# A change to a kernel

A Trainium2 kernel in raw Bass. Each change is traced through the code before it is run; then its result is given, and at the end why.

## The inputs

From the reference program:

~~~python
kernel_name = 'mk_gnn_preln_d1_gnn_r8_719f78'
~~~

The reference program's inputs, by name, type and shape:

~~~text
x: float32 [12500, 128]
src: int32 [212500]
dst: int32 [212500]
edge_attr_128: float32 [212500, 128]
edge_weight1: float32 [212500, 1]
L0_gnn_Wq: float32 [128, 128]
L0_gnn_bq: float32 [128]
L0_gnn_Wk: float32 [128, 128]
L0_gnn_bk: float32 [128]
L0_gnn_Wv: float32 [128, 128]
L0_gnn_bv: float32 [128]
L0_gnn_Wo: float32 [128, 128]
L0_gnn_bo: float32 [128]
L0_gnn_lam: float32 []
~~~

## The kernel

This version passes the check below. Parts that the changes do not touch are left out, as marked.

~~~python
import itertools
from contextlib import ExitStack
import concourse.bass as bass
from concourse import mybir
ALU = mybir.AluOpType
ACT = mybir.ActivationFunctionType
AX_X = mybir.AxisListType.X
F32 = mybir.dt.float32
I32 = mybir.dt.int32
BF16 = mybir.dt.bfloat16
P = 128
N, E, F = 12500, 212500, 128
H, D = 8, 16
SCALE = 1.0 / D ** 0.5
EPS = 1e-5
SLOPE = 0.1
NT = -(-N // P)
NPAD = P * NT
HALF = NT // 14
NSTEP = NT // HALF
NCH = -(-E // (P * P))
T = NCH * P
EPAD = P * T
SUP = 16
NSUP = P // SUP
GRP = 4
NG = SUP // GRP
QUAD = 4
RING = 2 * NG
RST = 4
A = 3
CH = A * H
W1 = P + 1
ROW = 3 * CH
BIG = 2.0 ** 100
NN = NT + 1
NCOL = NCH * NSUP
NQUAD = NCOL // QUAD
NGRP = NCOL * NG
LB = 11
NB = NN // LB
NEARLY = 7
NBUF = 5
BUF = tuple(m % NBUF for m in range(NB))
PLACED = NEARLY * LB - 1
TINY = 2.0 ** -63
WIDE = (HALF,) * (NSTEP - 1) + (5, HALF - 5)
FROM = tuple(sum(WIDE[:k]) for k in range(len(WIDE)))
assert NCOL >= NN and NB * LB == NN and NB % 2 and NCOL % QUAD == 0 and SUP * H == P
def need(eng, sem, n):
    if not isinstance(n, int) or n > 0:
        eng.wait_ge(sem, n)
def gnn_kernel(nc, x, idx, dst_rows, dst_prev, dst_first, tile_first, ea, dist, wqvT, bqv, wkT, bk, woT, bo, lam,
               ident_in, iota_in, ramp_in, node_in, heads_in, out):
    q_tab = nc.dram_tensor("q_tab", (NPAD + P, F), F32, kind="Internal").ap()
    near_tab = nc.dram_tensor("near_tab", (NSUP, NCH, SUP, P), BF16, kind="Internal").ap()
    v_tab = nc.dram_tensor("v_tab", (NPAD, F), F32, kind="Internal").ap()
    pa_tab = nc.dram_tensor("pa_tab", (P, NCH, (A + 1) * W1), F32, kind="Internal").ap()
    state = nc.dram_tensor("state", (EPAD, ROW), F32, kind="Internal").ap()
# ... lines 60 to 64 left out
    with ExitStack() as ctx:
        def sb(name, shape, dt=F32):
            return ctx.enter_context(nc.sbuf_tensor(name, shape, dt))
        def sem(name):
            return ctx.enter_context(nc.semaphore(name))
# ... lines 70 to 100 left out
        def count(dve, m):
            dve.wait_ge(rows_in[BUF[m]], 16 * LB * (BUF[:m].count(BUF[m]) + 1))
            need(dve, rows_used, m)
            nc.vector.tensor_tensor(le[:, :, :], rows_i[:, BUF[m], :].rearrange("p (l i) -> p l i", i=P),
                                    nid[:, m * LB:(m + 1) * LB].unsqueeze(2).to_broadcast([P, LB, P]), ALU.is_le
                                    ).then_inc(le_ready, 1)
            dve.wait_ge(le_ready, m + 1)
            nc.vector.tensor_reduce(cnt[:, m * LB:(m + 1) * LB], le[:, :, :], AX_X, ALU.add).then_inc(rows_used, 1)
        def fetch_rows(pool, m, tile_i):
            if BUF[m] in BUF[:m]:
                pool.wait_ge(rows_used, max(k for k in range(m) if BUF[k] == BUF[m]) + 1)
            pool.sem_inc(rows_turns, 1)
            for j in range(LB):
                pool.indirect_dma_start(out=rows_i[:, BUF[m], j * P:(j + 1) * P], out_offset=None, in_=dst_rows,
                                        in_offset=bass.IndirectOffsetOnAxis(
                                            ap=tile_i[:, m * LB + j:m * LB + j + 1], axis=0)
                                        ).then_inc(rows_in[BUF[m]], 16)
        def fetch_sources(pool, q, g):
            for j in range(GRP):
                r = (NG * q + g) % RING
                pool.indirect_dma_start(out=qsrc[:, r, j, :], out_offset=None, in_=q_tab,
                                        in_offset=bass.IndirectOffsetOnAxis(
                                            ap=idx_sb[:, q, g * GRP + j:g * GRP + j + 1], axis=0)
                                        ).then_inc(q_in[r], 16)
        def fetch_results(pool, k):
            for j in range(WIDE[k]):
                at = FROM[k] + j + 1
                pool.indirect_dma_start(out=st[:, k % RST, j, :], out_offset=None, in_=state,
                                        in_offset=bass.IndirectOffsetOnAxis(ap=last_i[:, at:at + 1], axis=0)
                                        ).then_inc(st_in[k % RST], 16)
        block = ctx.enter_context(nc.Block())
# ... lines 132 to 134 left out
def node_pass(nc, env):
# ... lines 136 to 143 left out
    NLOAD = 9
    PARTS = (range(0, HALF // 2 + 1), range(HALF // 2 + 1, HALF))
    with ExitStack() as ctx:
        def sb(name, shape, dt=F32):
            return ctx.enter_context(nc.sbuf_tensor(name, shape, dt))
        def psum(name, shape):
            return ctx.enter_context(nc.psum_tensor(name, shape, F32))
# ... lines 151 to 183 left out
        at_f = sb("at_f", [P, 3])
        pa = sb("pa", [P, NCH, 2, W1])
        pen = pa[:, :, 0, 1:W1]
        att = pa[:, :, 1, 1:W1]
        bits = rows_i[:, 0:2, :].rearrange("p b n -> p (b n)").bitcast(BF16)
        at_row = bits[:, 0:T].rearrange("p (c n) -> p c n", n=P)
# ... lines 190 to 192 left out
        def by_chunk(tile):
            return tile.rearrange("p (c i) -> p c i", i=P)
# ... lines 195 to 233 left out
        def _(sp):
            def load(k, b):
                need(sp, stat_step, k - 1)
                sp.dma_start(xs[:, bass.ds(k * HALF, HALF), :].rearrange("p t f -> p (t f)"),
                             x_v[:, bass.ds(k * HALF * F, HALF * F)]).then_inc(x_in[b], 16)
            def store(k, b):
                sp.wait_ge(qv_copied, 2 * k + 2)
                sp.dma_start(q_v[:, bass.ds(k * HALF * F, HALF * F)], qs[:, b, :, :]).then_inc(q_out[b], 16)
                sp.dma_start(v_v[:, bass.ds(k * HALF * F, HALF * F)], vs[:, b, :, :]).then_inc(v_out[b], 16)
            sp.dma_start(first_i[:, :], dst_first.rearrange("o (p c) -> (o p) c", c=NCH)).then_inc(first_in, 16)
            sp.dma_start(ramp[:, :], env["ramp_in"].to_broadcast([P, P])).then_inc(first_in, 16)
# ... lines 245 to 264 left out
            sp.wait_ge(near_ready, 1)
            for a in range(NSUP):
                sp.dma_start(near_tab.rearrange("a c m i -> a m c i")[a], near[a * SUP:(a + 1) * SUP, :, :]
                             ).then_inc(near_out, 16)
        @block.scalar
        def _(act):
# ... lines 271 to 279 left out
            def spread(k, b):
                act.wait_ge(mv_ready, k + 1)
                nc.scalar.activation(sd[:, bass.ds(k * HALF, HALF)], mv[:, b, :, 1], ACT.Sqrt,
                                     bias=eps_sb[:, 0:1]).then_inc(sd_ready, 1)
            def norm_relu(k, b):
                act.wait_ge(nmr_ready, k + 1)
                for j in range(HALF):
                    n = bass.ds(k * HALF + j, 1)
                    h = nc.scalar.activation(hb[:, b, j, :], xs[:, n, :].rearrange("p o f -> p (o f)"), ACT.Relu,
                                             bias=nmr[:, n], scale=rstd[:, n])
                h.then_inc(h_ready, 1)
            def copy_turned(k, b):
                act.wait_ge(hT_ready, k + 1)
                need(act, qv_ready, 2 * k - 2)
                nc.scalar.copy(hT[:, b, :, :], hT_ps[:, b, 0:HALF, :]).then_inc(hT_copied, 1)
            act.wait_ge(made, 1)
            spread(0, 0)
# ... lines 297 to 303 left out
            def pair(w):
                copy_turned(2 * w - 1, 1)
                spread(2 * w + 2, 0)
                norm_relu(2 * w + 1, 1)
                copy_turned(2 * w, 0)
                spread(2 * w + 3, 1)
                norm_relu(2 * w + 2, 0)
# ... lines 311 to 318 left out
            for a in range(A - 1):
                act.dma_start(pa_tab[:, :, a * W1:(a + 1) * W1], pa[:, :, 0, :]).then_inc(pa_out, 16)
            act.wait_ge(clipped_ready, 1)
            nc.scalar.activation(clipped[:, :], clipped[:, :], ACT.Ln).then_inc(ln_ready, 1)
            act.wait_ge(ln_ready, 1)
            nc.scalar.activation(power[:, :], clipped[:, :], ACT.Exp, scale=lam_sb[:, 0:1]).then_inc(power_ready, 1)
            act.wait_ge(pa_ready, 1)
            act.dma_start(pa_tab[:, :, (A - 1) * W1:], pa[:, :, :, :].rearrange("p c k i -> p c (k i)")
                          ).then_inc(pa_out, 16)
        @block.tensor
        def _(pe):
            def turn(k, b):
                pe.wait_ge(h_ready, k + 1)
                need(pe, hT_copied, k - 1)
                for j in range(HALF):
                    t = nc.tensor.transpose(hT_ps[:, b, j, :], hb[:, b, j, :], ident[:, :])
                t.then_inc(hT_ready, 1)
            def project(k, b):
                pe.wait_ge(hT_copied, k + 1)
                for part, tiles in enumerate(PARTS):
                    need(pe, qv_copied, 2 * k - 1 + part)
                    for j in tiles:
                        m = nc.tensor.matmul(qv_ps[:, j, :], hT[:, b, j, :], wqv_sb[:, :], start=True, stop=True)
                    m.then_inc(qv_ready, 1)
# ... lines 343 to 360 left out
        def _(pool):
            nc.gpsimd.memset(pa[:, :, 0, 0:1], -BIG).then_inc(pa_heads, 1)
            nc.gpsimd.memset(pa[:, :, 1, 0:1], 0.0).then_inc(pa_heads, 1)
            pool.wait_ge(tiles_ready, 2)
            for m in range(NEARLY):
                fetch_rows(pool, m, tile_i)
        @block.vector
        def _(dve):
# ... lines 369 to 373 left out
                def against(n, tile):
                    return ramp[:, 0:n].unsqueeze(1).to_broadcast([P, NCH, n]), tile.unsqueeze(2).to_broadcast([P, NCH, n])
# ... lines 376 to 390 left out
            def take_tiles():
                dve.wait_ge(tiles_counted, 1)
                nc.vector.tensor_scalar(tile_f[:, :], tiles_ps, -1.0, 0.0, ALU.add, ALU.max).then_inc(tiles_ready, 1)
                dve.wait_ge(tiles_ready, 1)
                nc.vector.tensor_copy(tile_i[:, :], tile_f[:, :]).then_inc(tiles_ready, 1)
            def normalise(k, b):
                dve.wait_ge(sd_ready, k + 1)
                n = bass.ds(k * HALF, HALF)
                nc.vector.reciprocal(rstd[:, n], sd[:, n]).then_inc(rstd_ready, 1)
                dve.wait_ge(rstd_ready, k + 1)
                nc.vector.scalar_tensor_tensor(out=nmr[:, n], in0=mv[:, b, :, 0], scalar=-1.0, in1=rstd[:, n],
                                               op0=ALU.mult, op1=ALU.mult).then_inc(nmr_ready, 1)
            def node_stats(k, w, b):
                dve.wait_ge(x_in[b], 16 * (w + 1))
                for j in range(HALF):
                    s = nc.vector.bn_stats(stats[:, b, j, :],
                                           xs[:, bass.ds(k * HALF + j, 1), :].rearrange("p o f -> p (o f)"))
                s.then_inc(stat_step, 1)
                dve.wait_ge(stat_step, k + 1)
                need(dve, nmr_ready, k - 1)
                dve.sem_inc(dve_turns, 1)
                for j in range(HALF):
                    a = nc.vector.bn_aggr(mv[:, b, j, :], stats[:, b, j, :])
                a.then_inc(mv_ready, 1)
            def take_qv(k, w, b):
                need(dve, q_out[b], 16 * w)
                need(dve, v_out[b], 16 * w)
                for part, tiles in enumerate(PARTS):
                    dve.wait_ge(qv_ready, 2 * k + 1 + part)
                    j0, j1 = tiles[0], tiles[-1] + 1
                    for o, c0 in ((qs, 0), (vs, F)):
                        c = nc.vector.tensor_tensor(o[:, b, j0:j1, :], qv_ps[:, j0:j1, c0:c0 + F],
                                                    bqv_sb[:, None, c0:c0 + F].to_broadcast([P, j1 - j0, F]),
                                                    ALU.add)
                    c.then_inc(qv_copied, 1)
            def pair(w, ahead):
                for b in range(2):
                    k = 2 * w + b
                    if ahead > b:
                        node_stats(k + 3, w + 1 + b, 1 - b)
                    if ahead >= b:
                        normalise(k + 2, b)
                    take_qv(k, w, b)
            def marks():
# ... lines 435 to 438 left out
                dve.wait_ge(step, 3)
                nc.vector.tensor_scalar(pen, by_chunk(same[:, :]), -1.0, BIG, ALU.add, ALU.mult).then_inc(pen_ready, 1)
                nc.vector.tensor_tensor(near[:, :, :], by_chunk(dst_i[:, 0, :]),
                                        dst_i[:, 0, ::P].unsqueeze(2).to_broadcast([P, NCH, P]), ALU.subtract
                                        ).then_inc(near_ready, 1)
                dve.wait_ge(dist_in, 16)
                dve.wait_ge(pen_ready, 1)
                nc.vector.tensor_scalar(keep[:, :], dist_sb[:, :], TINY, lam0[:, 0:1], ALU.is_ge, ALU.max
                                        ).then_inc(step, 1)
                dve.wait_ge(step, 4)
                nc.vector.tensor_scalar(clipped[:, :], dist_sb[:, :], TINY, None, ALU.max).then_inc(clipped_ready, 1)
                nc.vector.tensor_tensor(mine, dst_i[:, 0, :], nfirst[:, 1:2].to_broadcast([P, T]), ALU.is_equal
                                        ).then_inc(step, 1)
# ... lines 452 to 458 left out
                dve.wait_ge(step, 9)
                nc.vector.scalar_tensor_tensor(out=whole_pen[:, :], in0=nfirst[:, 2:3], scalar=BIG, in1=cont_pen[:, :],
                                               op0=ALU.mult, op1=ALU.add).then_inc(step, 1)
                nc.vector.tensor_copy(at_i[:, 0:1], nfirst[:, 3:4]).then_inc(step, 1)
                dve.wait_ge(step, 11)
                nc.vector.tensor_scalar(at_i[:, 1:2], at_i[:, 0:1], P - 1, None, ALU.bitwise_and).then_inc(step, 1)
                dve.wait_ge(step, 12)
                nc.vector.tensor_copy(at_f[:, 0:1], at_i[:, 1:2]).then_inc(step, 1)
                dve.wait_ge(step, 13)
                nc.vector.tensor_tensor(at_f[:, 1:2], nfirst[:, 3:4], at_f[:, 0:1], ALU.subtract).then_inc(step, 1)
                nc.vector.scalar_tensor_tensor(out=at_f[:, 2:3], in0=at_f[:, 0:1], scalar=float(SUP),
                                               in1=nid[:, NCOL:NCOL + 1], op0=ALU.mult, op1=ALU.add).then_inc(step, 1)
                dve.wait_ge(step, 15)
                nc.vector.scalar_tensor_tensor(out=at_f[:, 0:1], in0=at_f[:, 1:2], scalar=float(P), in1=at_f[:, 2:3],
                                               op0=ALU.mult, op1=ALU.add).then_inc(step, 1)
                dve.wait_ge(step, 16)
                nc.vector.tensor_copy(fix_i[:, :], at_f[:, 0:1]).then_inc(step, 1)
            mark_tiles()
            node_stats(0, 0, 0)
            take_tiles()
            node_stats(1, 0, 1)
            normalise(0, 0)
            node_stats(2, 1, 0)
            normalise(1, 1)
            dve.wait_ge(consts, 16 * NLOAD)
            nc.vector.tensor_scalar(lam0[:, :], lam_sb[:, :], 0.0, None, ALU.is_le).then_inc(step, 1)
            pair(0, 2)
            for w in range(1, NSTEP // 2):
                pair(w, min(2, 2 * (NSTEP // 2 - 1 - w) - 1))
                if w == 3 or w == 4:
                    count(dve, w - 3)
            marks()
            dve.wait_ge(step, 17)
            dve.wait_ge(power_ready, 1)
            nc.vector.tensor_tensor(att, by_chunk(power[:, :]), by_chunk(keep[:, :]), ALU.mult).then_inc(pa_ready, 1)
        def nodes_done(eng):
            eng.wait_ge(h_ready, NSTEP)
            eng.wait_ge(hT_copied, NSTEP)
            eng.wait_ge(qv_copied, 2 * NSTEP)
            eng.wait_ge(pa_ready, 1)
            for b in range(2):
                eng.wait_ge(q_out[b], 16 * (NSTEP // 2))
                eng.wait_ge(v_out[b], 16 * (NSTEP // 2))
            eng.wait_ge(zeros_out, 16)
            eng.wait_ge(near_out, 16 * NSUP)
            eng.wait_ge(pa_out, 16 * A)
        return nodes_done
def edge_pass(nc, env):
    ident, wk_sb, bk_col, heads, node_col, nid, tile_f, cnt = (env[k] for k in (
        "ident", "wk_sb", "bk_col", "heads", "node_col", "nid", "tile_f", "cnt"))
    bases, last_i, has, fix_i, whole_pen, cont_pen = (env[k] for k in (
        "bases", "last_i", "has", "fix_i", "whole_pen", "cont_pen"))
    idx_sb, idx_in, count, qsrc, q_in, tile_i, fetch_rows, fetch_sources, fetch_results = (env[k] for k in (
        "idx_sb", "idx_in", "count", "qsrc", "q_in", "tile_i", "fetch_rows", "fetch_sources", "fetch_results"))
    q_tab, idx, ea, state, state_u, near_tab, pa_tab, dst_rows = (env[k] for k in (
        "q_tab", "idx", "ea", "state", "state_u", "near_tab", "pa_tab", "dst_rows"))
    with ExitStack() as ctx:
        def sb(name, shape, dt=F32):
            return ctx.enter_context(nc.sbuf_tensor(name, shape, dt))
        def psum(name, shape):
            return ctx.enter_context(nc.psum_tensor(name, shape, F32))
        sem = env["sem"]
        ea_sb = sb("ea_sb", [P, QUAD, SUP * P])
        near_sb = sb("near_sb", [P, QUAD, SUP, P], BF16)
        picked = sb("picked", [P, 2])
        pa_sb = sb("pa_sb", [P, QUAD, A + 1, W1])
        window = sb("window", [P, RING, GRP, F])
        onehot = sb("onehot", [P, 2, GRP * P])
        kq = sb("kq", [P, 2, 2, GRP * P])
        prod = sb("prod", [P, 2, A, GRP * P])
        terms = sb("terms", [P, 2, A, W1])
        sums = sb("sums", [P, 2, 3, A, W1])
        diffs = sb("diffs", [P, 2, A, W1])
        shifted = sb("shifted", [P, A, P])
        held = sb("held", [P, NSUP, 3, A])
        rows = sb("rows", [P, 2, SUP, ROW])
        last_f = sb("last_f", [P, NN])
        edge_i = sb("edge_i", [P, 4, NT], I32)
        edge_f = sb("edge_f", [P, 8, NT])
        ends_rows = sb("ends_rows", [P, 3, CH])
        flat = window[0:CH, :, :, :].rearrange("p g j f -> p (g j f)")
        def part_of(at, k, n):
            return flat[:, at:at + k * n].rearrange("p (k n) -> p k n", k=k)
        ends = part_of(0, 5, P)
        open_ = part_of(5 * P, 3, W1)
        diff, fac, scaled = (part_of(5 * P + 3 * W1 + 2 * P * k, 2, P) for k in range(3))
        carry_t = onehot[0:CH, 0, 0:3 * P].rearrange("p (k n) -> p k n", k=3)
        pens = sb("pens", [P, 2, CH])
        carry = sb("carry", [P, 3, CH])
        fix = sb("fix", [P, 3, CH])
        best = sb("best", [P, CH])
        cdiff = sb("cdiff", [P, 2, CH])
        cfac = sb("cfac", [P, 2, CH])
        part = sb("part", [P, 2, 2, CH])
        fixed = sb("fixed", [P, 3, CH])
        k_ps = psum("k_ps", [P, 2, GRP * P])
        qd_ps = psum("qd_ps", [P, GRP * P])
        qs_ps = psum("qs_ps", [P, 2, GRP * P])
        max_ps = psum("max_ps", [P, A, W1])
        lg_ps = psum("lg_ps", [P, A, W1])
        t_ps = psum("t_ps", [P, 4 * P])
        near_in = [sem(f"near_in{q}") for q in range(QUAD)]
        ea_in = [sem(f"ea_in{q}") for q in range(QUAD)]
        pa_in = [sem(f"pa_in{q}") for q in range(QUAD)]
        window_in = [sem(f"window_in{r}") for r in range(RING)]
        onehot_ready = sem("onehot_ready")
        k_ready = sem("k_ready")
        k_copied = sem("k_copied")
        qd_ready = sem("qd_ready")
        qd_copied = sem("qd_copied")
        qs_turned = sem("qs_turned")
        kd_ready = sem("kd_ready")
        prods_ready = sem("prods_ready")
        heads_summed = sem("heads_summed")
        logits_used = sem("logits_used")
        held_ready = sem("held_ready")
        terms_ready = sem("terms_ready")
        max_ready = sem("max_ready")
        max_copied = sem("max_copied")
        shift_ready = sem("shift_ready")
        diffs_ready = sem("diffs_ready")
        exps_ready = sem("exps_ready")
        weighted_ready = sem("weighted_ready")
        sums_ready = sem("sums_ready")
        sums_turned = sem("sums_turned")
        rows_ready = sem("rows_ready")
        rows_out = [sem("rows_out0"), sem("rows_out1")]
        ones_ready = sem("ones_ready")
        pool_turns = sem("pool_turns1")
        step = sem("tile_step")
        edge_step = sem("edge_step")
        ends_in = sem("ends_in")
        fix_in = sem("fix_in")
        fix_out = sem("fix_out")
        pens_ready = sem("pens_ready")
        ends_turned = sem("ends_turned")
        join_step = sem("join_step")
# ... lines 596 to 603 left out
        def over_units(eng, unit):
            for q in range(QUAD):
                unit(0, q)
            with eng.Fori(1, NQUAD - 1) as h:
                for q in range(QUAD):
                    unit(h, q)
            for q in range(QUAD):
                unit(NQUAD - 1, q)
        def exists(h, q, m):
            return not (isinstance(h, int) and not 0 <= NG * (QUAD * h + q) + m < NGRP)
        def is_last(h, q):
            return isinstance(h, int) and QUAD * h + q == NCOL - 1
        def slot(q, m):
            return (NG * q + m) % RING, (NG * q + m) // RING
        def scanned(h, q):
            return None if isinstance(h, int) and QUAD * h + q < 1 else QUAD * h + q - 1
        @block.sync
        def _(sp):
            env["nodes_done"](sp)
            sp.wait_ge(env["bases_in"], 16)
            def unit(h, q):
                u = QUAD * h + q
                if not isinstance(h, int) or h > 0:
                    sp.wait_ge(qs_turned, NG * (u - QUAD + 1))
                    sp.dma_start(idx_sb[:, q, :], idx[bass.ds(u, 1), :, :].rearrange("a p n -> (a p) n")
                                 ).then_inc(idx_in[q], 16)
                need(sp, onehot_ready, NG * (u - QUAD + 1))
                sp.dma_start(near_sb[:, q, :, :].rearrange("p m i -> p (m i)"),
                             near_tab[bass.ds(u % NSUP, 1), bass.ds(u // NSUP, 1), :, :].rearrange(
                                 "a c m i -> (a c) (m i)").to_broadcast([P, SUP * P])).then_inc(near_in[q], 16)
                need(sp, k_ready, NG * (u - QUAD + 1))
                sp.dma_start(ea_sb[:, q, :], ea[bass.ds(u, 1), :, :].rearrange("a p n -> (a p) n")
                             ).then_inc(ea_in[q], 16)
                for g in range(NG):
                    r, _ = slot(q, g)
                    _, base = nc.values_load_multi_w_load_instructions(
                        bases[0:1, bass.ds(u * SUP + g * GRP, GRP)], engines=(mybir.EngineType.SP,),
                        min_val=0, max_val=N, skip_runtime_bounds_check_because="dst is a node's number")
                    need(sp, qd_ready, NG * u + g - RING + 1)
                    for j in range(GRP):
                        sp.dma_start(window[:, r, j, :], q_tab[bass.ds(base[j], P), :]).then_inc(window_in[r], 16)
                need(sp, weighted_ready, u - QUAD + 1)
                sp.dma_start(pa_sb[:, q, :, :].rearrange("p k i -> p (k i)"),
                             pa_tab[bass.ds(u % NSUP * SUP, SUP), bass.ds(u // NSUP, 1), :].to_broadcast(
                                 [SUP, H, (A + 1) * W1])).then_inc(pa_in[q], 16)
            over_units(sp, unit)
            for b in range(2):
                sp.wait_ge(rows_out[b], 16 * (NCOL // 2))
            sp.dma_start(ends_rows[:, :, :].rearrange("p k c -> p (k c)"), state_u[NCOL - NSUP:NCOL, P - 1, :, :]
                         ).then_inc(ends_in, 16)
            sp.wait_ge(ends_in, 16)
        @block.gpsimd
        def _(pool):
            def unit(h, q):
                u = QUAD * h + q
                pool.wait_ge(idx_in[q], 16 * (h + 1))
                for g in range(NG):
                    need(pool, qs_turned, NG * u + g - RING + 1)
                    pool.sem_inc(pool_turns, 1)
                    fetch_sources(pool, q, g)
# ... lines 664 to 670 left out
            pool.indirect_dma_start(out=fix[:, :, :].rearrange("p k c -> p (k c)"), out_offset=None, in_=state,
                                    in_offset=bass.IndirectOffsetOnAxis(ap=fix_i[:, 0:1], axis=0)
                                    ).then_inc(fix_in, 16)
            fetch_rows(pool, NB - 1, tile_i)
            pool.wait_ge(fixed_ready, 1)
            pool.indirect_dma_start(out=state, out_offset=bass.IndirectOffsetOnAxis(ap=fix_i[:, 0:1], axis=0),
                                    in_=fixed[:, :, :].rearrange("p k c -> p (k c)"), in_offset=None
                                    ).then_inc(fix_out, 16)
# ... lines 679 to 685 left out
        def _(pe):
            def sums_of_heads(h, q, m):
                n = NG * (QUAD * h + q) + m
                g = m % NG
                pe.wait_ge(prods_ready, n + 1)
                if g == 0:
                    need(pe, logits_used, QUAD * h + q + m // NG)
                for j in range(GRP):
                    t = nc.tensor.matmul(lg_ps[2 * SUP * j:2 * SUP * (j + 1), :, 1:W1], heads[:, g, :],
                                         prod[:, m % 2, :, j * P:(j + 1) * P], start=g == 0, stop=g == NG - 1)
                t.then_inc(heads_summed, 1)
            def keys(h, q, m):
                n = NG * (QUAD * h + q) + m
                p, g = (q + m // NG) % QUAD, m % NG
                if g == 0:
                    pe.wait_ge(ea_in[p], 16 * (h + (q + m // NG) // QUAD + 1))
                need(pe, kd_ready, n - 1)
                nc.tensor.matmul(k_ps[:, m % 2, :], wk_sb[:, :], ea_sb[:, p, g * GRP * P:(g + 1) * GRP * P],
                                 start=True, stop=True).then_inc(k_ready, 1)
            def pick(h, q, m):
                n = NG * (QUAD * h + q) + m
                r, w = slot(q, m)
                pe.wait_ge(window_in[r], 16 * GRP * (2 * h + w + 1))
                need(pe, qd_copied, n)
                pe.wait_ge(onehot_ready, n + 1)
                for j in range(GRP):
                    at = slice(j * P, (j + 1) * P)
                    t = nc.tensor.matmul(qd_ps[:, at], window[:, r, j, :], onehot[:, m % 2, at], start=True, stop=True)
                t.then_inc(qd_ready, 1)
            def turn(h, q, m):
                n = NG * (QUAD * h + q) + m
                r, w = slot(q, m)
                need(pe, prods_ready, n - 1)
                pe.wait_ge(q_in[r], 16 * GRP * (2 * h + w + 1))
                for j in range(GRP):
                    t = nc.tensor.transpose(qs_ps[:, m % 2, j * P:(j + 1) * P], qsrc[:, r, j, :], ident[:, :])
                t.then_inc(qs_turned, 1)
            def turn_sums(v, b, k):
                if k == 0:
                    pe.wait_ge(max_copied, v + 1)
                else:
                    pe.wait_ge(sums_ready, v + 1)
                need(pe, rows_ready, 3 * v + k)
                for a in range(A):
                    t = nc.tensor.transpose(t_ps[:, a * P:(a + 1) * P], sums[:, b, k, a, 1:W1],
                                            ident[:, :])
                t.then_inc(sums_turned, 1)
            def unit(h, q):
                v = scanned(h, q)
                for g in range(NG):
                    if exists(h, q, g + 1):
                        pick(h, q, g + 1)
                        keys(h, q, g + 1)
                    if is_last(h, q) and g == NG - 1:
                        for k in range(3):
                            turn_sums(NCOL - 2, 0, k)
                    if exists(h, q, g - 1) and g != 1:
                        sums_of_heads(h, q, g - 1)
                    if g < 3 and v is not None and (not isinstance(v, int) or v > 0):
                        turn_sums(v - 1, q % 2, g)
                    if exists(h, q, g + 1):
                        turn(h, q, g + 1)
                    if g == 1:
                        sums_of_heads(h, q, g - 1)
            env["nodes_done"](pe)
            keys(0, 0, 0)
            pick(0, 0, 0)
            turn(0, 0, 0)
            over_units(pe, unit)
            sums_of_heads(NQUAD, 0, -1)
            for k in range(3):
                turn_sums(NCOL - 1, 1, k)
            pe.wait_ge(ends_in, 16)
            pe.wait_ge(pens_ready, 2)
            for k in range(3):
                nc.tensor.transpose(k_ps[0:CH, 0, k * P:(k + 1) * P], ends_rows[:, k, :], ident[:, :])
            for k in range(2):
                t = nc.tensor.transpose(qd_ps[0:CH, k * P:(k + 1) * P], pens[:, k, :], ident[:, :])
            t.then_inc(ends_turned, 1)
            pe.wait_ge(carry_ready, 3)
            for k in range(3):
                t = nc.tensor.transpose(qs_ps[:, 0, k * CH:(k + 1) * CH], carry_t[:, k, :], ident[0:CH, 0:CH])
            t.then_inc(carry_turned, 1)
        @block.scalar
        def _(act):
            def take_k(h, q, m):
                n = NG * (QUAD * h + q) + m
                act.wait_ge(k_ready, n + 1)
                need(act, prods_ready, n - 1)
                nc.scalar.activation(kq[:, m % 2, 0, :], k_ps[:, m % 2, :], ACT.Identity, bias=bk_col[:, 0:1]
                                     ).then_inc(k_copied, 1)
            def take_qd(h, q, m):
                n = NG * (QUAD * h + q) + m
                act.wait_ge(qd_ready, n + 1)
                nc.scalar.copy(kq[:, m % 2, 1, :], qd_ps[:, :]).then_inc(qd_copied, 1)
            def seed(v):
                act.wait_ge(heads_summed, NG * (v + 1))
                need(act, held_ready, v - 1)
                nc.scalar.copy(lg_ps[:, :, 0], held[:, bass.ds(v % NSUP, 1), 0, :].rearrange("p s a -> p (s a)"))
                need(act, sums_ready, v)
                nc.scalar.copy(terms[:, 0:2, :, 0], held[:, bass.ds(v % NSUP, 1), 1:3, :].rearrange(
                    "p s k a -> p (s k) a")).then_inc(terms_ready, 1)
            def take_max(v, b):
                act.wait_ge(max_ready, v + 1)
                nc.scalar.copy(sums[:, b, 0, :, :], max_ps[:, :, :]).then_inc(max_copied, 1)
            def exps(v):
                act.wait_ge(diffs_ready, v + 1)
                nc.scalar.activation(terms[:, 0, :, 1:W1], diffs[:, 1, :, 1:W1], ACT.Exp, scale=SCALE)
                nc.scalar.activation(max_ps[:, :, :], diffs[:, 0, :, :], ACT.Exp, scale=SCALE).then_inc(exps_ready, 1)
            def take_rows(v, b, k):
                act.wait_ge(sums_turned, 3 * v + k + 1)
                if k == 0:
                    need(act, rows_out[b], 16 * (v // 2))
                nc.scalar.copy(rows[:, b, :, k * CH:(k + 1) * CH].rearrange("p r (a h) -> p a r h", a=A),
                               t_ps[:, 0:A * P].rearrange("p (a r h) -> p a r h", a=A, h=H)
                               ).then_inc(rows_ready, 1)
            def hold(v, b):
                nc.scalar.copy(held[:, bass.ds(v % NSUP, 1), :, :].rearrange("p s k a -> p (s k) a"),
                               sums[:, b, :, :, P]).then_inc(held_ready, 1)
            def store(v, b):
                act.wait_ge(rows_ready, 3 * (v + 1))
                act.dma_start(state_u[bass.ds(v, 1), :, :, :].rearrange("u p r k -> (u p) (r k)"),
                              rows[:, b, :, :].rearrange("p r k -> p (r k)")).then_inc(rows_out[b], 16)
            def finish_unit(v, b):
                take_rows(v, b, 2)
                hold(v, b)
                store(v, b)
            def unit(h, q):
                v = scanned(h, q)
                for g in range(NG):
                    if exists(h, q, g + 1):
                        take_qd(h, q, g + 1)
                        take_k(h, q, g + 1)
                    done = v is not None and (not isinstance(v, int) or v > 0)
                    if g == 0 and v is not None:
                        seed(v)
                    if g < 2 and done:
                        take_rows(v - 1, q % 2, g)
                    if g == 0 and v is not None:
                        take_max(v, 1 - q % 2)
                    if g == 2 and done:
                        finish_unit(v - 1, q % 2)
                    if g == 2 and v is not None:
                        exps(v)
                    if is_last(h, q) and g == NG - 1:
                        take_rows(NCOL - 2, 0, 0)
                        take_rows(NCOL - 2, 0, 1)
                        finish_unit(NCOL - 2, 0)
            env["nodes_done"](act)
            act.wait_ge(ones_ready, 3)
            take_k(0, 0, 0)
            take_qd(0, 0, 0)
            over_units(act, unit)
            seed(NCOL - 1)
            take_max(NCOL - 1, 1)
            take_rows(NCOL - 1, 1, 0)
            exps(NCOL - 1)
            take_rows(NCOL - 1, 1, 1)
            finish_unit(NCOL - 1, 1)
            act.wait_ge(diff_ready, 1)
            nc.scalar.activation(fac, diff, ACT.Exp, scale=SCALE).then_inc(fac_ready, 1)
            act.wait_ge(cdiff_ready, 1)
            nc.scalar.activation(cfac[:, :, :], cdiff[:, :, :], ACT.Exp, scale=SCALE).then_inc(cfac_ready, 1)
            for b in range(2):
                act.wait_ge(rows_out[b], 16 * (NCOL // 2))
        @block.vector
        def _(dve):
            env["nodes_done"](dve)
            nc.vector.memset(held[:, :, 0, :], -BIG).then_inc(ones_ready, 1)
            nc.vector.memset(held[:, :, 1:3, :], 0.0).then_inc(ones_ready, 1)
            nc.vector.memset(diffs[:, 0, :, 0:1], -BIG).then_inc(ones_ready, 1)
            def pick_mask(h, q, m):
                n = NG * (QUAD * h + q) + m
                p, g = (q + m // NG) % QUAD, m % NG
                if g == 0:
                    dve.wait_ge(near_in[p], 16 * (h + (q + m // NG) // QUAD + 1))
                need(dve, qd_ready, n - 1)
                nc.vector.tensor_scalar(onehot[:, m % 2, :].rearrange("p (j i) -> p j i", j=GRP),
                                        near_sb[:, p, :, :].rearrange("p (j g) i -> p g j i", g=NG)[:, g, :, :],
                                        node_col[:, 0:1], None, ALU.is_equal, ALU.add, accum_out=picked[:, m % 2:m % 2 + 1]
                                        ).then_inc(onehot_ready, 1)
            def products(h, q, g):
                n = NG * (QUAD * h + q) + g
                dve.wait_ge(k_copied, n + 1)
                dve.wait_ge(qd_copied, n + 1)
                need(dve, heads_summed, n - 1)
                nc.vector.scalar_tensor_tensor(out=prod[:, g % 2, 2, :], in0=k_ps[:, g % 2, :], scalar=bk_col[:, 0:1],
                                               in1=kq[:, g % 2, 1, :], op0=ALU.add, op1=ALU.mult
                                               ).then_inc(kd_ready, 1)
                dve.wait_ge(qs_turned, n + 1)
                nc.vector.tensor_tensor(prod[:, g % 2, 0:2, :],
                                        qs_ps[:, g % 2, :].unsqueeze(1).to_broadcast([P, 2, GRP * P]),
                                        kq[:, g % 2, :, :], ALU.mult).then_inc(prods_ready, 1)
            def running_max(v, p, n, b):
                dve.wait_ge(terms_ready, v + 1)
                dve.wait_ge(pa_in[p], 16 * n)
                need(dve, sums_turned, 3 * (v - 1))
                need(dve, held_ready, v - 1)
                pen = pa_sb[:, p, 0:A, :]
                nc.vector.tensor_tensor_scan(max_ps[:, :, :].rearrange("p a i -> p (a i)"),
                                             pen.rearrange("p a i -> p (a i)"),
                                             lg_ps[:, :, :].rearrange("p a i -> p (a i)"), -BIG, ALU.add, ALU.max
                                             ).then_inc(max_ready, 1)
                dve.wait_ge(max_copied, v + 1)
                nc.vector.tensor_tensor(diffs[:, 1, :, 1:W1], lg_ps[:, :, 1:W1], sums[:, b, 0, :, 1:W1], ALU.subtract
                                        ).then_inc(logits_used, 1)
                nc.vector.tensor_tensor(shifted[:, :, :], max_ps[:, :, 0:P],
                                        pen[:, :, 1:W1], ALU.add).then_inc(shift_ready, 1)
                dve.wait_ge(shift_ready, v + 1)
                nc.vector.tensor_tensor(diffs[:, 0, :, 1:W1], shifted[:, :, :], max_ps[:, :, 1:W1], ALU.subtract
                                        ).then_inc(diffs_ready, 1)
            def running_sums(v, p, b):
                dve.wait_ge(exps_ready, v + 1)
                nc.vector.tensor_tensor(terms[:, 1, :, 1:W1], terms[:, 0, :, 1:W1],
                                        pa_sb[:, p, A, 1:W1].unsqueeze(1).to_broadcast([P, A, P]), ALU.mult
                                        ).then_inc(weighted_ready, 1)
                dve.wait_ge(weighted_ready, v + 1)
                for k in (1, 2):
                    s = nc.vector.tensor_tensor_scan(sums[:, b, k, :, :].rearrange("p a i -> p (a i)"),
                                                     max_ps[:, :, :].rearrange("p a i -> p (a i)"),
                                                     terms[:, k - 1, :, :].rearrange("p a i -> p (a i)"), 0.0,
                                                     ALU.mult, ALU.add)
                s.then_inc(sums_ready, 1)
            def unit(h, q):
                v = scanned(h, q)
                p, n = (q - 1) % QUAD, h + (q + QUAD - 1) // QUAD
                early = isinstance(h, int) and h == 0
                for g in range(NG):
                    if is_last(h, q) and g == 3:
                        running_sums(v, p, 1 - q % 2)
                    products(h, q, g)
                    if early and (g == 2 or q == QUAD - 1 and g == 1):
                        count(dve, 2 + q + (q == QUAD - 1 and g == 2))
                    if early and q == QUAD - 1 and g == 2:
                        dve.wait_ge(env["rows_used"], NEARLY)
                        place(0, PLACED, 0)
                    if exists(h, q, g + 2):
                        pick_mask(h, q, g + 2)
                    if g == 0 and v is not None:
                        running_max(v, p, n, 1 - q % 2)
                    if g == 3 and v is not None and not is_last(h, q):
                        running_sums(v, p, 1 - q % 2)
            def join_ends():
                dve.wait_ge(ends_turned, 1)
                nc.vector.tensor_copy(ends[:, 0:3, :], k_ps[0:CH, 0, 0:3 * P].rearrange("p (k n) -> p k n", k=3))
                nc.vector.tensor_copy(ends[:, 3:5, :], qd_ps[0:CH, 0:2 * P].rearrange("p (k n) -> p k n", k=2)
                                      ).then_inc(join_step, 1)
                dve.wait_ge(join_step, 1)
                nc.vector.tensor_tensor_scan(open_[:, 0, 1:W1], ends[:, 3, :], ends[:, 0, :], -BIG, ALU.add, ALU.max
                                             ).then_inc(join_step, 1)
                dve.wait_ge(join_step, 2)
                nc.vector.tensor_tensor(diff[:, 0, :], open_[:, 0, 0:P], ends[:, 3, :], ALU.add
                                        ).then_inc(join_step, 1)
                nc.vector.tensor_tensor(diff[:, 1, :], ends[:, 0, :], open_[:, 0, 1:W1], ALU.subtract)
                dve.wait_ge(join_step, 3)
                nc.vector.tensor_tensor(diff[:, 0, :], diff[:, 0, :], open_[:, 0, 1:W1], ALU.subtract
                                        ).then_inc(diff_ready, 1)
                dve.wait_ge(fac_ready, 1)
                for k in range(2):
                    m = nc.vector.tensor_tensor(scaled[:, k, :], ends[:, 1 + k, :], fac[:, 1, :], ALU.mult)
                m.then_inc(join_step, 1)
                dve.wait_ge(join_step, 4)
                for k in range(2):
                    m = nc.vector.tensor_tensor_scan(open_[:, 1 + k, 1:W1], fac[:, 0, :], scaled[:, k, :], 0.0,
                                                     ALU.mult, ALU.add)
                m.then_inc(join_step, 1)
                dve.wait_ge(join_step, 5)
                nc.vector.tensor_tensor(carry_t[:, 0, :], open_[:, 0, 0:P], ends[:, 4, :], ALU.add
                                        ).then_inc(carry_ready, 1)
                for k in (1, 2):
                    nc.vector.tensor_copy(carry_t[:, k, :], open_[:, k, 0:P]).then_inc(carry_ready, 1)
# ... lines 957 to 959 left out
            def join_fix():
                dve.wait_ge(join_step, 6)
                dve.wait_ge(fix_in, 16)
                nc.vector.tensor_tensor(best[:, :], carry[:, 0, :], fix[:, 0, :], ALU.max).then_inc(join_step, 1)
                dve.wait_ge(join_step, 7)
                nc.vector.tensor_tensor(cdiff[:, 0, :], carry[:, 0, :], best[:, :], ALU.subtract)
                nc.vector.tensor_tensor(cdiff[:, 1, :], fix[:, 0, :], best[:, :], ALU.subtract
                                        ).then_inc(cdiff_ready, 1)
                dve.wait_ge(cfac_ready, 1)
# ... lines 969 to 976 left out
            def place(m0, m1, done):
# ... lines 978 to 984 left out
                at, low, tile, row, over, four, left, sofar = n
                nc.vector.tensor_scalar(at, last_f[:, m0 + 1:m1 + 1], -1.0, 0.0, ALU.add, ALU.max
                                        ).then_inc(edge_step, 1)
                dve.wait_ge(edge_step, done + 1)
# ... lines 989 to 993 left out
                dve.wait_ge(edge_step, done + 4)
                nc.vector.tensor_tensor(tile, at, low, ALU.subtract).then_inc(edge_step, 1)
                dve.wait_ge(edge_step, done + 5)
                nc.vector.tensor_scalar(row, tile, 1.0 / (P * NCH), 0.5 / NCH - 0.5, ALU.mult, ALU.add
# ... lines 998 to 1019 left out
                dve.wait_ge(edge_step, done + 16)
                nc.vector.tensor_tensor(sofar, sofar, four, ALU.subtract).then_inc(edge_step, 1)
                dve.wait_ge(edge_step, done + 17)
                nc.vector.scalar_tensor_tensor(out=four, in0=low, scalar=float(SUP), in1=four, op0=ALU.mult,
# ... lines 1024 to 1035 left out
            nc.vector.tensor_copy(pens[:, 1, :], cont_pen[:, 0:1].to_broadcast([P, CH])).then_inc(pens_ready, 1)
            nc.vector.memset(open_[:, 0, 0:1], -BIG)
            nc.vector.memset(open_[:, 1:3, 0:1], 0.0)
            dve.wait_ge(heads_summed, NGRP)
# ... lines 1040 to 1046 left out
        def edges_done(eng):
            for b in range(2):
                eng.wait_ge(rows_out[b], 16 * (NCOL // 2))
            eng.wait_ge(carry_turned, 1)
            eng.wait_ge(cfac_ready, 1)
            eng.wait_ge(fix_out, 16)
            eng.wait_ge(edge_step, 40)
        return edges_done
def out_pass(nc, env):
    ident, has, x_v, v_v, out_v, st, st_in, fetch_results = (env[k] for k in (
        "ident", "has", "x_v", "v_v", "out_v", "st", "st_in", "fetch_results"))
    with ExitStack() as ctx:
        def sb(name, shape, dt=F32):
            return ctx.enter_context(nc.sbuf_tensor(name, shape, dt))
        def psum(name, shape):
            return ctx.enter_context(nc.psum_tensor(name, shape, F32))
# ... lines 1063 to 1092 left out
        NS = len(WIDE)
        def tiles(k):
            return (k * HALF, HALF) if not isinstance(k, int) else (FROM[k], WIDE[k])
        def columns(k):
            at, n = tiles(k)
            return bass.ds(at * F, n * F)
        @block.sync
        def _(sp):
            env["edges_done"](sp)
            sp.dma_start(wo_sb[:, :], env["woT"]).then_inc(wo_in, 16)
            for j in range(GRP):
                sp.dma_start(bo_sb[:, j, :], env["bo"]).then_inc(wo_in, 16)
            for k in range(NS):
                r, n = k % RST, WIDE[k]
                need(sp, res_ready, k - RST + 1)
                sp.dma_start(vs[:, r, 0:n, :], v_v[:, columns(k)]).then_inc(in_sem[r], 16)
                sp.dma_start(xs[:, r, 0:n, :], x_v[:, columns(k)]).then_inc(in_sem[r], 16)
        @block.gpsimd
        def _(pool):
            for k in range(RST, NS):
                pool.wait_ge(step[1], k - RST + 1)
                pool.sem_inc(pool_turns, 1)
                fetch_results(pool, k)
        @block.tensor
        def _(pe):
            def turn(k, b):
                pe.wait_ge(hv_ready, k + 1)
                for j in range(tiles(k)[1]):
                    t = nc.tensor.transpose(hT_ps[:, b, j, :], hv[:, b, j, :], ident[:, :])
                t.then_inc(hvT_ready, 1)
            def project(k, b):
                need(pe, res_ready, k - 1)
                wide = tiles(k)[1]
                for j in range(0, wide, GRP):
                    n = min(GRP, wide - j)
                    nc.tensor.matmul(z_ps[:, b, j:j + n, :], ones[:, :], bo_sb[:, 0:n, :], start=True, stop=False)
                pe.wait_ge(hvT_copied, k + 1)
                for j in range(wide):
                    m = nc.tensor.matmul(z_ps[:, b, j, :], hvT[:, b, j, :], wo_sb[:, :], start=False,
                                         stop=j in (GRP - 1, wide - 1))
                m.then_inc(z_ready, 1)
# ... lines 1134 to 1148 left out
        def _(act):
            def copy(k, b):
                act.wait_ge(hvT_ready, k + 1)
                n = tiles(k)[1]
                nc.scalar.copy(hvT[:, b, 0:n, :], hT_ps[:, b, 0:n, :]).then_inc(hvT_copied, 1)
            def store(k, b):
                act.wait_ge(res_ready, k + 1)
                act.dma_start(out_v[:, columns(k)], res[:, b, 0:tiles(k)[1], :]).then_inc(res_out[b], 16)
            def take_z(k, b):
                act.wait_ge(z_ready, k + 1)
                need(act, res_ready, k - 1)
                n = tiles(k)[1]
                nc.scalar.copy(z[:, b, 0:n, :], z_ps[:, b, 0:n, :]).then_inc(z_copied, 1)
            env["edges_done"](act)
            copy(0, 0)
            copy(1, 1)
            take_z(0, 0)
            with act.Fori(1, NS // 2 - 1) as w:
                copy(2 * w, 0)
                take_z(2 * w - 1, 1)
                store(2 * w - 2, 0)
                copy(2 * w + 1, 1)
                take_z(2 * w, 0)
                store(2 * w - 1, 1)
            for k in range(2 * (NS // 2 - 1), NS):
                copy(k, k % 2)
                take_z(k - 1, (k - 1) % 2)
                store(k - 2, k % 2)
# ... lines 1177 to 1182 left out
        def _(dve):
            def scores(k, w, b):
# ... lines 1185 to 1196 left out
                nc.vector.tensor_tensor(score_m[:, b, 0:n, :], score[:, 0:n, :],
                                        has[:, bass.ds(at, n)].unsqueeze(2).to_broadcast([P, n, H]),
                                        ALU.mult).then_inc(step[3], 1)
                dve.wait_ge(step[3], k + 1)
# ... lines 1201 to 1206 left out
            def finish(k, w, b):
                n = tiles(k)[1]
                dve.wait_ge(z_copied, k + 1)
                nc.vector.scalar_tensor_tensor(out=z_ps[:, b, 0:n, :], in0=z_ps[:, b, 0:n, :], scalar=SLOPE,
                                               in1=z[:, b, 0:n, :], op0=ALU.mult, op1=ALU.max).then_inc(y_step, 1)
                dve.wait_ge(y_step, k + 1)
                need(dve, res_out[b], 16 * w)
                nc.vector.tensor_tensor(res[:, b, 0:n, :], z_ps[:, b, 0:n, :], xs[:, k % RST, 0:n, :], ALU.add
                                        ).then_inc(res_ready, 1)
# ... lines 1216 to 1225 left out
def kernel(**inputs):
# ... lines 1227 to 1230 left out
    def padded(a, rows, value):
        tail = np.full((rows - a.shape[0],) + a.shape[1:], value, a.dtype)
        return np.concatenate([a, tail])
# ... lines 1234 to 1236 left out
    before = np.concatenate([np.full(1, -1, dst.dtype), dst[:-1]])
    at = np.arange(P)
    def by_unit(a):
        return a.reshape((NSUP, GRP, NG, NCH, P) + a.shape[1:])
    ea = by_unit(padded(g["edge_attr_128"], EPAD, 0)).transpose(3, 0, 5, 2, 1, 4)
    arrays = {
# ... lines 1243 to 1247 left out
        "tile_first": by_unit(dst)[..., 0].transpose(3, 0, 2, 1).reshape(1, T),
        "ea": ea.reshape(NCH * NSUP, F, SUP * P),
        "dist": padded(g["edge_weight1"], EPAD, 1).reshape(P, T),
        "wqvT": np.concatenate([g["L0_gnn_Wq"].T, g["L0_gnn_Wv"].T], axis=1),
# ... lines 1252 to 1267 left out
    for name, a in arrays.items():
        a = np.ascontiguousarray(a)
        feeds[f"in_{name}"] = a
        args.append(nc.dram_tensor(f"in_{name}", a.shape, mybir.dt.from_np(a.dtype), kind="ExternalInput").ap())
    args.append(nc.dram_tensor("out_0", (NPAD, F), F32, kind="ExternalOutput").ap())
# ... lines 1273 to 1276 left out
~~~

## The check

Each version is built for the chip and then run in the instruction-level simulator with its race detector on. The run must end, and the outputs must be finite and agree with the reference within bounds. A version can fail by a data race, a semaphore race, a deadlock, NaN or inf, wrong values, a read of memory that it has not written, or a refusal by the build. The simulator fills memory that was never written with NaN and refuses most reads of bytes that still belong to an earlier tile.

## Change 1, to the kernel above

~~~diff
--- before.py
+++ after.py
@@ -527,6 +527,7 @@
         kq = sb("kq", [P, 2, 2, GRP * P])
         prod = sb("prod", [P, 2, A, GRP * P])
         terms = sb("terms", [P, 2, A, W1])
+        logits = sb("logits", [P, A, W1])
         sums = sb("sums", [P, 2, 3, A, W1])
         diffs = sb("diffs", [P, 2, A, W1])
         shifted = sb("shifted", [P, A, P])
@@ -780,8 +781,9 @@
                 nc.scalar.copy(kq[:, m % 2, 1, :], qd_ps[:, :]).then_inc(qd_copied, 1)
             def seed(v):
                 act.wait_ge(heads_summed, NG * (v + 1))
+                nc.scalar.copy(logits[:, :, 1:W1], lg_ps[:, :, 1:W1]).then_inc(logits_used, 1)
                 need(act, held_ready, v - 1)
-                nc.scalar.copy(lg_ps[:, :, 0], held[:, bass.ds(v % NSUP, 1), 0, :].rearrange("p s a -> p (s a)"))
+                nc.scalar.copy(logits[:, :, 0], held[:, bass.ds(v % NSUP, 1), 0, :].rearrange("p s a -> p (s a)"))
                 need(act, sums_ready, v)
                 nc.scalar.copy(terms[:, 0:2, :, 0], held[:, bass.ds(v % NSUP, 1), 1:3, :].rearrange(
                     "p s k a -> p (s k) a")).then_inc(terms_ready, 1)
@@ -884,11 +886,10 @@
                 pen = pa_sb[:, p, 0:A, :]
                 nc.vector.tensor_tensor_scan(max_ps[:, :, :].rearrange("p a i -> p (a i)"),
                                              pen.rearrange("p a i -> p (a i)"),
-                                             lg_ps[:, :, :].rearrange("p a i -> p (a i)"), -BIG, ALU.add, ALU.max
+                                             logits[:, :, :].rearrange("p a i -> p (a i)"), -BIG, ALU.add, ALU.max
                                              ).then_inc(max_ready, 1)
-                dve.wait_ge(max_copied, v + 1)
-                nc.vector.tensor_tensor(diffs[:, 1, :, 1:W1], lg_ps[:, :, 1:W1], sums[:, b, 0, :, 1:W1], ALU.subtract
-                                        ).then_inc(logits_used, 1)
+                dve.wait_ge(max_ready, v + 1)
+                nc.vector.tensor_tensor(diffs[:, 1, :, 1:W1], logits[:, :, 1:W1], max_ps[:, :, 1:W1], ALU.subtract)
                 nc.vector.tensor_tensor(shifted[:, :, :], max_ps[:, :, 0:P],
                                         pen[:, :, 1:W1], ALU.add).then_inc(shift_ready, 1)
                 dve.wait_ge(shift_ready, v + 1)
~~~

### Trace

1. The diff, in order.
 - It adds `logits`, an SBUF tile [P, 3, 129] F32, 1548 bytes per partition.
 - `seed(v)` on ScalarE copies `lg_ps[:, :, 1:W1]` to `logits` and increments `logits_used`. The `held` column now goes to `logits[:, :, 0]` instead of `lg_ps`.
 - The VectorE scan reads `logits` instead of `lg_ps`.
 - `dve.wait_ge(max_copied, v + 1)` becomes `dve.wait_ge(max_ready, v + 1)`. The `diffs[:, 1]` subtract reads `logits` and `max_ps` instead of `lg_ps` and `sums`, and drops its `logits_used` increment.

2. Are all of `logits`' bytes written before the first read? Columns 1..128 come from the first copy and column 0 from the second. Both precede the `terms` copy that carries `terms_ready`. `running_max(v)` starts with `wait_ge(terms_ready, v + 1)`. For v=0, ScalarE writes both parts and raises `terms_ready` to 1, and the scan then starts. No unwritten element is read.

3. `logits` has one slot, so does `seed(v)` overwrite it while VectorE reads v-1? In unit v, at g==2, ScalarE runs `exps(v-1)`, which waits `diffs_ready >= v`. That increment sits on the `diffs[:, 0]` op, behind the scan and the `diffs[:, 1]` subtract on VectorE, a strict FIFO engine; the subtract is also separated from it by the `shift_ready` wait. `seed(v)` comes at g==0 of unit v+1. For v=1, `exps(0)` is in unit 1 and `seed(1)` in unit 2. For v=NCOL-1, `exps(NCOL-2)` is in the last unit and `seed(NCOL-1)` follows `over_units`. The overwrite is ordered.

4. Does the moved `logits_used` release PE too early or too late? `seed(v)` waits `heads_summed >= 4(v+1)`, copies, then raises `logits_used` to v+1. PE's `sums_of_heads` for unit u at g==0 waits `logits_used >= u`. Unit 0 needs none; unit 1 needs 1, given by `seed(0)`, whose condition is `heads_summed >= 4`, all from unit 0. No cycle appears. VectorE no longer touches `lg_ps` here, so PE's next write there follows the only reader.

5. Are the operands legal? The scan takes two SBUF inputs starting at partition 0 and writes PSUM F32. The subtract takes one SBUF and one PSUM input, within the one-PSUM-input limit. The ScalarE copy reads PSUM and writes SBUF. The outer tiles' declarations are left out, so the space total cannot be formed; 1548 bytes is small.

6. What did the removed wait order? `max_copied` is incremented by `take_max(v, b)`: `nc.scalar.copy(sums[:, b, 0, :, :], max_ps[:, :, :])`, which itself waits only `max_ready >= v + 1`. Before the change, VectorE's next access to `max_ps` came after that copy. Now VectorE waits the same `max_ready >= v + 1` and issues `diffs[:, 1]`, reading `max_ps[:, :, 1:W1]`, then `shifted`, reading `max_ps[:, :, 0:P]`.

7. For v=0: the scan ends and `max_ready` becomes 1. ScalarE, past `seed(0)`, stands at `take_max(0, 1)`; VectorE stands at the subtract. Both are released by one increment. Does any other semaphore separate them? The subtract has no further wait; `shifted` has none; `diffs[:, 0]` waits only VectorE's own `shift_ready`. `take_max` waits on nothing after `max_ready`. In a middle trip such as v=9, ScalarE first does `take_rows(8, ., 0)`, which may shift the time but orders nothing.

8. Is the overlap a conflict when both only read? `max_ps` is 1548 bytes per partition, a single 2 KiB bank, over all four quadrants. The Trainium skill's PSUM page says two different engines on one bank and quadrant at once collide, ScalarE reads against VectorE reads included, with wrong data and an error. The `logits` copy does not cover `max_ps`. Byte-level there is no write between the two, so the finding rests on bank access alone.

9. Are the later writes to `max_ps` ordered? The scan of v+1 waits `terms_ready >= v + 2`, which ScalarE raises after `take_max(v)`. `sums[:, b, 0]` is no longer read by VectorE here; PE's `turn_sums` still waits `max_copied`. These hold.

10. Weighing: the data flow and values are preserved, and no deadlock or unwritten read appears. The remaining fault is the unordered ScalarE and VectorE access to the one bank of `max_ps`, met at the first scanned unit and repeated each unit. The forecast is a PSUM bank conflict; the doubt is whether the check counts two reads.

Verdict before the run: it fails with a data race (chance of passing: 24 in 100).

### Result

The version failed with a data race.

~~~text
PsumBankConflict: PSUM bank conflict (core 0): Activation READ(max_ps) and the earlier DVE READ(max_ps) both use PSUM bank 5, partitions 0-31, and nothing orders them: the earlier instruction is DVE instruction #343 and engine Activation is only synchronized with DVE instructions through #341.
Prior Instruction I-6129 : DVE TensorTensor out=[dt.float32@shifted_set:[[384, 128], [1, 384]]] in=[dt.float32@max_ps_set:[[387, 128], [129, 3], [1, 128]], dt.float32@pa_sb_set+1:[[2064, 128], [129, 3], [1, 128]]] op=AluOpType.add  update:S[shift_ready]++1
Current Instruction I-5406 : ACT TensorCopy wait:S[max_ready]>=1 out=[dt.float32@sums_set:[[2322, 128], [1, 387]]] in=[dt.float32@max_ps_set:[[387, 128], [1, 387]]]  update:S[max_copied]++1
~~~

## Trying a fix

Steps 6 to 8 found this fault: with `wait_ge(max_ready, v + 1)`, DVE instruction #343, the `shifted` add, and `take_max`'s copy both read `max_ps` in PSUM bank 5. A repair must order that copy before these reads; restoring only the `max_copied` wait does so.

~~~diff
--- before.py
+++ after.py
@@ -889,5 +889,5 @@
                                              logits[:, :, :].rearrange("p a i -> p (a i)"), -BIG, ALU.add, ALU.max
                                              ).then_inc(max_ready, 1)
-                dve.wait_ge(max_ready, v + 1)
+                dve.wait_ge(max_copied, v + 1)
                 nc.vector.tensor_tensor(diffs[:, 1, :, 1:W1], logits[:, :, 1:W1], max_ps[:, :, 1:W1], ALU.subtract)
                 nc.vector.tensor_tensor(shifted[:, :, :], max_ps[:, :, 0:P],
~~~

`max_copied` reaches v + 1 only after the scan and ScalarE's copy of `max_ps`, so the three VectorE operations that read the bank follow both. `exps(v)` still waits for `diffs_ready`. No cycle arises: `take_max(v)` needs only `max_ready`, raised before the new wait. `logits` and the early `logits_used` stay. The remaining doubt is an ordering of `logits` or `lg_ps` that the first fault hid, or a use in left-out lines. Chance of passing: 90 in 100.

The patched version passed the check.

The run confirms that ordering the copy first removes the conflict; the patched version was not run on a chip. The patch cures the fault, giving up the change's release of the subtract by `max_ready` alone. One reason was too narrow: "needs only `max_ready`". From v = 1, `take_max(v)` also stands behind `take_rows(v - 1, q % 2, 0)`, which waits for `sums_turned`; that closes no cycle. "A repair must order that copy before these reads" was too strict: ordering these reads before the copy, for instance by a wait for `diffs_ready` in `take_max`, would keep them apart as well (not run).

## Why change 1 failed

The rule is the one on the Trainium skill's PSUM page: two engines in one bank and 32-partition quadrant collide, reads against reads included. Before the change, the wait on ScalarE's completed copy kept VectorE's reads of `max_ps` apart from it. By that page a chip would be harmed whenever the two overlap in time: colliding reads mostly return wrong data and raise an error (not run).

The trace in hindsight. The forecast was right. Steps 6 to 8 decided it, and the result settles step 10's doubt, "whether the check counts two reads": it does.

One false step: step 7 places ScalarE at `take_max(0, 1)`; v = 0 is scanned in unit 1, where `take_max(v, 1 - q % 2)` with q = 1 is `take_max(0, 0)`. The finding does not depend on that index. Step 5 left the space total open because declarations are left out; the run reached execution, so the build accepted it, and the patched version passed with `logits` in place.

To carry over. When a change replaces a wait on another engine's copy out of a PSUM tile with a wait on the tile's producer, check whether both engines then read the same bank and quadrant unordered: two reads there conflict as well.
